# A change to a kernel

A Trainium2 kernel in raw Bass. Each change is traced through the code before it is run; then its result is given, and at the end why.

## The inputs

From the reference program:

~~~python
kernel_name = 'mk_prb_d1_jaxref_r4_7dc0e7'
~~~

The reference program's inputs, by name, type and shape:

~~~text
L0_attn_inputs_q: float32 [1, 4096, 256]
L0_attn_wq: float32 [256, 256]
L0_attn_bq: float32 [256]
L0_attn_aq: float32 [1]
L0_attn_wk: float32 [256, 256]
L0_attn_bk: float32 [256]
L0_attn_ak: float32 [1]
L0_attn_wv: float32 [256, 256]
L0_attn_bv: float32 [256]
L0_attn_av: float32 [1]
L0_attn_wo: float32 [256, 256]
L0_attn_bo: float32 [256]
L0_ffn_wqkv: float32 [2, 256, 1536]
L0_ffn_q_scale: float32 [2, 64]
L0_ffn_k_scale: float32 [2, 64]
L0_ffn_wo: float32 [2, 512, 256]
L0_ffn_ln_g: float32 [2, 256]
L0_ffn_ln_b: float32 [2, 256]
L0_ffn_w1: float32 [2, 256, 1364]
L0_ffn_b1: float32 [2, 1364]
L0_ffn_w2: float32 [2, 682, 256]
L0_ffn_b2: float32 [2, 256]
~~~

## The kernel

This version passes the check below. Parts that the changes do not touch are left out, as marked.

~~~python
from contextlib import ExitStack
import numpy as np
import concourse.bass as bass
from concourse import mybir
F32 = mybir.dt.float32
BF16 = mybir.dt.bfloat16
I32 = mybir.dt.int32
ALU = mybir.AluOpType
ACT = mybir.ActivationFunctionType
AX = mybir.AxisListType
P = 128
S, D = 4096, 256
T = S // P
DC = D // P
H, DH = 16, D // 16
VW = 32
EPS = 1e-5
G = 512
NG = S // G
Q_PARTS = (0, 0, 1, 1, 0, 2, 1, 2)
K_PARTS = (0, 1, 0, 1, 2, 0, 2, 1)
# ... lines 22 to 28 left out
    def after(self, *points):
        for p in points:
            if p is not None and p[2] > self.seen.get(p[0], 0):
                self.e.wait_ge(p[1], p[2])
                self.seen[p[0]] = p[2]
        return self.e
    def did(self, ins):
        self.n += 1
        ins.then_inc(self.sem, 1)
        return (self.name, self.sem, self.n)
# ... lines 39 to 44 left out
    def did(self, ins):
        self.n += 16
        ins.then_inc(self.sem, 16)
        return (self.name, self.sem, self.n)
class Machine:
# ... lines 50 to 55 left out
        self.sp = Engine(nc, ctx, nc.sync, "sp")
# ... lines 57 to 59 left out
    def stores(self, name):
        self.store_sems.append(Loads(self.nc, self.ctx, name))
        return self.store_sems[-1]
    def barrier(self):
        marks = [e.last() for e in (self.pe, self.act, self.dve, self.pool)]
        marks += [(s.name, s.sem, s.n) for s in self.store_sems]
        for e in (self.pe, self.act, self.dve, self.pool, self.sp):
# ... lines 67 to 88 stand in the diff
    t, n, r, pol = (sb("pow_" + k, [P, w], F32) for k in ("t", "n", "r", "pol"))
    bits = sb("pow_bits", [P, w], I32)
    ln2_hi = float(np.float32(0.693359375))
    ln2_lo = float(np.log(2.0) - 0.693359375)
# ... lines 93 to 95 left out
    dve.after(ready)
    step(dve.e.tensor_scalar(t[:, :], alpha, log_c, None, ALU.mult))
    step(dve.e.tensor_scalar(n[:, :], t[:, :], float(1.0 / np.log(2.0)), None, ALU.mult))
    step(dve.e.tensor_scalar(n[:, :], n[:, :], magic, None, ALU.add))
    step(dve.e.tensor_scalar(n[:, :], n[:, :], -magic, None, ALU.add))
    step(dve.e.scalar_tensor_tensor(out=r[:, :], in0=n[:, :], scalar=-ln2_hi, in1=t[:, :],
                                    op0=ALU.mult, op1=ALU.add))
    step(dve.e.scalar_tensor_tensor(out=r[:, :], in0=n[:, :], scalar=-ln2_lo, in1=r[:, :],
                                    op0=ALU.mult, op1=ALU.add))
    inverse_factorials = [1.0 / float(np.prod(np.arange(1, k + 1))) for k in range(8, 0, -1)]
    step(dve.e.tensor_scalar(pol[:, :], r[:, :], inverse_factorials[0], None, ALU.mult))
# ... lines 107 to 113 left out
def project(M, const, keep, dram):
    nc, pe, act, dve, pool, sp = M.nc, M.pe, M.act, M.dve, M.pool, M.sp
    ident, ones = const["ident"], const["ones"]
    with ExitStack() as ctx:
        def sb(name, shape, dt=F32):
            return ctx.enter_context(nc.sbuf_tensor(name, shape, dt))
        x = sb("x_tiles", [P, T, D])
        xT = sb("xn_T", [P, DC, S])
        w = {n: sb("w_" + n, [P, DC, D]) for n in "qkv"}
        wsq = {n: sb("wsq_" + n, [P, DC, D]) for n in "qkv"}
        bcol = {n: sb("b_" + n, [P, DC]) for n in "qk"}
        brow = sb("bv_row", [P, D])
        alpha = sb("alpha", [P, 3])
        scale = sb("yat_scale", [P, 3])
        sel = sb("head_select", [P, P // DH])
        wcol = sb("w_norm_cols", [P, 2 * DC])
        wrow = sb("wv_norm_row", [P, D])
        stats = sb("ln_stats", [P, T, 6])
        mv = sb("ln_mean_var", [P, T, 2])
        rstd, tmp, xsq = sb("ln_rstd", [P, T]), sb("ln_tmp", [P, T]), sb("x_norms", [P, T])
        sq_junk = sb("sq_junk", [P, 2, D])
        xsq_T = sb("xsq_T", [P, DC, G])
        xs = sb("x_norm_row", [P, G])
        dd = sb("dist_base", [P, 2, G])
        dsq = sb("dot_sq", [P, 2, G])
        den = sb("dist", [P, 2, G])
        y = sb("yat", [P, 2, G])
        ysq = sb("yat_sq", [P, 2, G])
        r1 = sb("split_rest", [P, 2, G])
        parts = [sb(f"part{i}", [P, 2, G], BF16) for i in range(3)]
        vaug = sb("values", [P, T, H, VW])
        ps = [ctx.enter_context(nc.psum_tensor(f"p1_ps{i}", [P, G], F32)) for i in range(8)]
        xload = []
        x_dram = dram["x"].rearrange("(t p) d -> p t d", p=P)
        for g in range(NG):
            xload.append(M.sems(f"x{g}"))
# ... lines 150 to 152 left out
        wl = M.sems("weights")
# ... lines 154 to 156 left out
        for n in "qk":
            for c in range(DC):
                wl.did(sp.e.dma_start(bcol[n][:, c:c + 1],
                                      dram["b" + n][c * P:(c + 1) * P].rearrange("(p a) -> p a", a=1)))
        weights = wl.did(sp.e.dma_start(brow[:, :], dram["bv"].partition_broadcast(P)))
        cleared = pool.did(pool.e.memset(sel[:, :], 1.0))
        pool.after(cleared)
        low = pool.did(pool.e.affine_select(out=sel[:, :], in_=sel[:, :], compare_op=ALU.is_ge, fill=0.0,
                                            base=0, pattern=[[-DH, P // DH]], channel_multiplier=1))
        pool.after(low)
        sel_ready = pool.did(pool.e.affine_select(out=sel[:, :], in_=sel[:, :], compare_op=ALU.is_ge,
                                                  fill=0.0, base=DH - 1, pattern=[[DH, P // DH]],
                                                  channel_multiplier=-1))
        for t in range(T):
            dve.after((xload[t // 4].name, xload[t // 4].sem, 16))
            st = dve.did(dve.e.bn_stats(stats[:, t, :], x[:, t, :]))
            if t:
                dve.after(prev)
                dve.e.bn_aggr(mv[:, t - 1, :], stats[:, t - 1, :])
            prev = st
        dve.after(prev)
# ... lines 178 to 184 stand in the diff
        normed, evac, normsq = [], [], []
        for t in range(T):
            normed.append(dve.did(dve.e.tensor_scalar(x[:, t, :], x[:, t, :], mv[:, t, 0:1],
                                                      rstd[:, t:t + 1], ALU.subtract, ALU.mult)))
        xn_store = M.stores("xn")
        for g in range(NG):
# ... lines 191 to 196 stand in the diff
                                          accum_out=xsq[:, t:t + 1]))
            normsq.append(xn)
        xn_norms = xn
        pe.after(const["ready"])
        for g in range(NG):
            for c in range(DC):
                i = (g * DC + c) % 2
                pe.after(evac[g * DC + c - 2] if g * DC + c >= 2 else None)
                for j in range(4):
                    pe.after(normed[4 * g + j])
                    tr = pe.e.transpose(ps[i][:, j * P:(j + 1) * P],
# ... lines 208 to 342 stand in the diff
    ident = const["ident"]
    half, quarter = keep["half"], keep["quarter"]
    Q4, Q2 = HALF // 4, HALF // 2
    def sb(name, shape, dt=F32):
        return ctx.enter_context(nc.sbuf_tensor(name, shape, dt))
# ... lines 348 to 350 left out
    va = [sb(f"head_values{i}", [P, T, VW]) for i in range(2)]
    p2 = [sb(f"pair{i}", [P, Q2]) for i in range(3)]
# ... lines 353 to 355 left out
    w = [sb(f"weights{i}", [P, S]) for i in range(NW)]
    pt = [sb(f"weights_T{i}", [P, G]) for i in range(3)]
# ... lines 358 to 365 left out
    NQ = sps[0].shape[1]
# ... lines 367 to 369 left out
    NT = len(tiles)
# ... lines 371 to 386 left out
    def scores(n, j):
# ... lines 388 to 391 left out
        for c in range(NQ // G):
            col = j * NQ + c * G
            mm = pe.e.matmul(buf[:, c * G:(c + 1) * G], qst[n % 4][:, :], kst[b][:, col:col + G],
# ... lines 395 to 408 left out
        done["den", k] = dve.did(dve.e.tensor_scalar(d, d, half[:, t, h:h + 1], 0.5 * EPS,
                                                     ALU.subtract, ALU.subtract))
# ... lines 411 to 413 left out
        done["p2", k] = pool.did(pool.e.tensor_tensor(pair[:, :], d[:, 0:Q2], d[:, Q2:HALF], ALU.mult))
# ... lines 415 to 419 left out
    def invert_pairs(k):
        pair, inv, inv4 = p2[k % 3], r2[k % 2], r4[k % 2]
# ... lines 422 to 436 left out
    def exponentials(n, i):
# ... lines 438 to 440 left out
        done["exp", n, i] = act.did(act.e.activation(o, o, ACT.Exp, bias=ntop[:, n % 4:n % 4 + 1],
                                                     scale=quarter[:, t, h:h + 1]))
# ... lines 443 to 453 left out
    def weigh(n, g):
        m = 8 * n + g
        pe.after(done["out_of", m], done.get(("raw", n - 2)))
        for j in range(4):
            keys = (4 * g + j) ^ (Q2 // P)
            mm = pe.e.matmul(ops[n % 2][j * VW:(j + 1) * VW, 0:P], va[(n // NT) % 2][:, keys, :],
# ... lines 460 to 473 left out
    def normalise(i):
        h, b = heads[i], i % 2
        dve.after(done["raw", (i + 1) * NT - 1], done.get(("scaled", i - 1)))
        rc = dve.did(dve.e.reciprocal(rsum[:, 0:NT], raw[b][:, 0:NT, DH]))
        dve.after(rc, done.get(("stored", i - 1)))
        done["scaled", i] = dve.did(dve.e.tensor_tensor(
            ho[:, 0:NT, :], raw[b][:, 0:NT, 0:DH],
            rsum[:, 0:NT].unsqueeze(2).broadcast_to([P, NT, DH]), ALU.mult))
# ... lines 482 to 490 left out
    part = pool.did(pool.e.memset(fold[:, :], 0.0))
    for j in range(P // VW):
        pool.after(part)
        part = pool.did(pool.e.affine_select(out=fold[:, :], in_=fold[:, :], compare_op=ALU.not_equal, fill=1.0,
# ... lines 495 to 542 left out
FH, FD = 8, 64
INNER = FH * FD
HID = int(D * 4 * 2 / 3)
FC = [(c, min(P, HID - c)) for c in range(0, HID, P)]
DEPTH = 2
WINDOW = 128
QK_SCALE = 8.0
MASKED = -3.0e38
def rope_tables():
# ... lines 552 to 559 left out
    scale = np.power(base[None, :], power[:, None]).astype(f)
    scale = np.concatenate([scale, scale], axis=-1)
    cos, sin = np.cos(freqs), np.sin(freqs)
    sign = np.where(np.arange(FD) < FD // 2, f(-1.0), f(1.0)).astype(f)
    return np.stack([cos * scale, sin * scale * sign, cos / scale, sin / scale * sign], axis=1).astype(f)
def feed_forward(M, const, dram, ctx, banks):
    nc, pe, act, dve, pool, sp = M.nc, M.pe, M.act, M.dve, M.pool, M.sp
    ident, ones = const["ident"], const["ones"]
    def sb(name, shape, dt=F32):
        return ctx.enter_context(nc.sbuf_tensor("f_" + name, shape, dt))
    wqkv = sb("wqkv", [P, DC, 3 * INNER])
    wo = sb("wo", [P, INNER // P, D])
    w1 = sb("w1", [P, DC, 2 * HID])
    w2 = sb("w2", [P, len(FC), D])
    b1 = sb("b1", [P, 2, len(FC)])
# ... lines 575 to 578 left out
    x = [sb(f"x{i}", [P, D]) for i in range(2)]
    rope0 = [sb(f"rope_in{i}", [P, 4, FD]) for i in range(2)]
    rope = sb("rope", [P, 4, FD])
    xT = [sb(f"xT{i}", [P, DC, P + 1]) for i in range(2)]
# ... lines 583 to 588 stand in the diff
    qT = sb("qT", [P, FH // 2, P])
    kT = [sb(f"kT{i}", [P, FH // 2, P]) for i in range(2)]
    s = sb("sim", [P, FH, 2 * WINDOW])
    top, ntop, rs, rsi = (sb(n, [P, FH]) for n in ("top", "ntop", "rs", "rsi"))
    x1 = [sb(f"x1_{i}", [P, D]) for i in range(2)]
    hs = sb("h_shift", [P, D // 2])
# ... lines 595 to 601 stand in the diff
    shift_sem = M.sems("f_shift")
    xs = [M.stores(f"f_x2_{i}") for i in range(2)]
    m = pool.did(pool.e.memset(mask[:, :], 0.0))
    pool.after(m)
# ... lines 606 to 612 left out
    bank_free = [[] for _ in banks]
    bank_at = [0]
    def bank():
        i = bank_at[0] % nb
        bank_at[0] += 1
        pe.after(*bank_free[i])
        bank_free[i] = []
        return i, banks[i]
    def free(i, *points):
        bank_free[i] = list(points)
# ... lines 623 to 627 left out
        for part in range(2):
# ... lines 629 to 636 left out
        for part in range(2):
# ... lines 638 to 648 left out
    stored = {}
# ... lines 650 to 658 left out
    weights = load_weights(0, [])
    load_window(0)
    prev = {}
    for i, (l, w) in enumerate(jobs):
        b, nbuf = i % 2, (i + 1) % 2
        if w == 0 and l:
            weights = load_weights(l, [pe.last(), act.last(), dve.last(), pool.last()])
            prev_win = {}
        cur = {}
        if i + 1 < len(jobs):
            load_window(i + 1)
        k, ps = bank()
        pe.after(loaded[i], const["ready"])
# ... lines 672 to 674 left out
        if w == 0:
            pool.after(prev.get("qkv2"))
            seam = pool.did(pool.e.memset(xT[b][:, 1, 0:1], 0.0))
        else:
            pool.after(prev["xT"], prev.get("qkv2"))
            seam = pool.did(pool.e.tensor_copy(xT[b][:, 1, 0:1], xT[nbuf][:, 1, P:P + 1]))
        pool.after(weights, loaded[i], prev.get("rotated"))
# ... lines 682 to 687 stand in the diff
        free(k, cur["xT"])
        cur["seam"] = seam
        yield
        def token_proj(part):
            k, ps = bank()
            pe.after(cur["xT"], seam, weights)
            for c in range(DC):
                src = xT[b][:, 0, 1:P + 1] if c == 0 else xT[b][:, 1, 0:P]
                mm = pe.e.matmul(ps[:, :], src, wqkv[:, c, part * INNER:(part + 1) * INNER],
                                 start=(c == 0), stop=(c == DC - 1))
# ... lines 698 to 704 stand in the diff
            sqd = act.did(act.e.activation(tmp[:, j, :], ps[:, :], ACT.Square))
            free(k, sqd)
        yield
# ... lines 708 to 713 stand in the diff
        yield
        dve.after(sqd)
        sm = dve.did(dve.e.tensor_reduce(ssq[:, :], tmp[:, :, :].rearrange("p j (h d) -> p (j h) d", d=FD), AX.X, ALU.add))
# ... lines 717 to 724 stand in the diff
            t3 = tmp[:, j, :].rearrange("p (h d) -> p h d", d=FD)
            eng.after(inv, got, sm, roped)
            n_ = eng.did(eng.e.tensor_tensor(q3, q3, rinv[:, j * FH:(j + 1) * FH].unsqueeze(2).broadcast_to([P, FH, FD]),
                                             ALU.mult))
            eng.after(n_)
# ... lines 730 to 732 left out
            eng.e.tensor_tensor(t3[:, :, 0:hf], q3[:, :, hf:FD], sinb[:, :, 0:hf], ALU.mult)
            t_ = eng.did(eng.e.tensor_tensor(t3[:, :, hf:FD], q3[:, :, 0:hf], sinb[:, :, hf:FD], ALU.mult))
            eng.after(t_)
            c_ = eng.did(eng.e.tensor_tensor(q3, q3, cosb, ALU.mult))
            eng.after(c_)
            rot.append(eng.did(eng.e.tensor_tensor(qk[:, j, :], qk[:, j, :], tmp[:, j, :], ALU.add)))
        yield
        turned = []
        for j in range(2):
            k, ps = bank()
            pe.after(rot[j])
            for c in range(FH // 2):
                tr = pe.e.transpose(ps[:, c * P:(c + 1) * P], qk[:, j, c * P:(c + 1) * P], ident[:, :])
            turned.append((k, ps, pe.did(tr)))
# ... lines 747 to 752 stand in the diff
            tdone = act.did(act.e.activation(dst[:, :, :], ps[:, :].rearrange("p (c n) -> p c n", n=P), ACT.Copy))
            free(k, tdone)
        cur["kT"] = tdone
        yield
        lo = WINDOW if w == 0 else 0
        for hp in range(0, FH // 2, 2):
            sims = [bank() for _ in range(2)]
            pe.after(tdone)
            for c in range(2):
                for e, (k, ps) in enumerate(sims):
                    r = slice(e * FD, (e + 1) * FD)
                    if w:
                        pe.e.matmul(ps[:, c * 2 * WINDOW:c * 2 * WINDOW + WINDOW], qT[r, hp + c, :],
                                    kT[nbuf][r, hp + c, :], start=True, stop=True)
                    mm = pe.e.matmul(ps[:, c * 2 * WINDOW + WINDOW:(c + 1) * 2 * WINDOW], qT[r, hp + c, :],
# ... lines 768 to 773 stand in the diff
                    out=s[:, 2 * hp + e:2 * hp + e + 3:2, lo:],
                    in0=ps[:, :].rearrange("p (c n) -> p c n", c=2)[:, :, lo:],
                    scalar=QK_SCALE, in1=mask[:, lo:].unsqueeze(1).broadcast_to([P, 2, 2 * WINDOW - lo]),
                    op0=ALU.mult, op1=ALU.add))
                free(k, masked)
            yield
        dve.after(masked, prev.get("exps"))
        mx = dve.did(dve.e.tensor_reduce(top[:, :], s[:, :, lo:], AX.X, ALU.max))
        dve.after(mx)
        nt = dve.did(dve.e.tensor_scalar(ntop[:, :], top[:, :], -1.0, None, ALU.mult))
        yield
        act.after(nt, prev.get("rsi"))
        for h in range(FH):
            cur["exps"] = ex = act.did(act.e.activation(s[:, h, lo:], s[:, h, lo:], ACT.Exp, bias=ntop[:, h:h + 1],
                                                        accum_out=rs[:, h:h + 1]))
        yield
        blocks = [(h, u) for h in range(FH) for u in ((0, 1) if w else (1,))]
        place = {}
        tfree = {}
        groups = [blocks[q:q + 4] for q in range(0, len(blocks), 4)]
        for q0 in range(0, len(groups), 2):
            pend = []
            for q in range(q0, min(q0 + 2, len(groups))):
                k, ps = bank()
                pe.after(ex)
                for z, (h, u) in enumerate(groups[q]):
                    tr = pe.e.transpose(ps[:, z * P:(z + 1) * P], s[:, h, u * P:(u + 1) * P], ident[:, :])
# ... lines 801 to 806 stand in the diff
                tdone = act.did(act.e.activation(sT[q][:, :], ps[:, :], ACT.Copy))
                free(k, tdone)
            yield
        k, ps = bank()
        pe.after(tdone, vdone, prev.get("vdone"))
        for h in range(FH):
            us = (0, 1) if w else (1,)
            for u in us:
                q, z = place[h, u]
                vv = v[nbuf] if u == 0 else v[b]
                mm = pe.e.matmul(ps[:, h * FD:(h + 1) * FD], sT[q][:, z * P:(z + 1) * P], vv[:, h * FD:(h + 1) * FD],
                                 start=(u == us[0]), stop=(u == us[-1]))
        cur["pv"] = cur["v_free"] = pv = pe.did(mm)
        cur["vdone"] = vdone
# ... lines 821 to 826 stand in the diff
                                         rsi[:, :].unsqueeze(2).broadcast_to([P, FH, FD]), ALU.mult))
        free(k, od)
        yield
        k, ps = bank()
        pe.after(od)
        for c in range(INNER // P):
# ... lines 833 to 838 stand in the diff
        yield
        k, ps = bank()
        pe.after(otd, weights)
# ... lines 842 to 847 stand in the diff
        free(k, x1d)
        free_x[i] = x1d
        sp.after(x1d, prev.get("normed"))
        shift_sem.did(sp.e.dma_start(hs[1:P, :], x1[b][0:P - 1, D // 2:D]))
        if w == 0:
            pool.after(prev.get("normed"))
# ... lines 854 to 858 left out
        yield
        dve.after(shifted, z, x1d, prev.get("agg"))
        dve.e.bn_stats(st[:, 0, :], x1[b][:, 0:D // 2])
        bs = dve.did(dve.e.bn_stats(st[:, 1, :], hs[:, :]))
        dve.after(bs)
        cur["agg"] = ag = dve.did(dve.e.bn_aggr(mv[:, :], st[:, :, :]))
# ... lines 865 to 872 stand in the diff
                                                         ALU.subtract, ALU.mult))
        yield
        k, ps = bank()
        pe.after(hd)
        for c in range(DC):
# ... lines 878 to 921 stand in the diff
        free(k, xd)
        sp.after(xd)
        stored[l, w] = xs[b].did(sp.e.dma_start(x_out[l][w * P:(w + 1) * P, :], x2[b][:, :]))
        cur["x1_free2"] = shifted
        prev = cur
        yield
def finish_all(M, const, dram):
    nc, pe, act, dve, pool, sp = M.nc, M.pe, M.act, M.dve, M.pool, M.sp
    with ExitStack() as ctx:
        def sb(name, shape, dt=F32):
            return ctx.enter_context(nc.sbuf_tensor("o_" + name, shape, dt))
# ... lines 933 to 935 left out
        hT = [sb(f"hT{i}", [P, DC * P]) for i in range(2)]
        pt = [ctx.enter_context(nc.psum_tensor(f"o_t{i}", [P, G], F32)) for i in range(2)]
        po = [ctx.enter_context(nc.psum_tensor(f"o_o{i}", [P, G], F32)) for i in range(2)]
# ... lines 939 to 942 left out
        weights = wl.did(sp.e.dma_start(bo[:, :], dram["bo"].partition_broadcast(P)))
        loaded, stored, turned, tdone, proj, d1 = {}, {}, {}, {}, {}, {}
# ... lines 945 to 951 left out
        for t in range(T):
# ... lines 953 to 956 left out
            for c in range(DC):
                tr = pe.e.transpose(pt[t % 2][:, c * P:(c + 1) * P], xa[b][:, 0, c * P:(c + 1) * P], const["ident"][:, :])
            turned[t] = pe.did(tr)
            act.after(turned[t], proj.get(t - 2))
            tdone[t] = act.did(act.e.activation(hT[t % 2][:, :], pt[t % 2][:, 0:DC * P], ACT.Copy))
            pe.after(tdone[t], d1.get(t - 2), weights)
            for c in range(DC):
                mm = pe.e.matmul(po[t % 2][:, 0:D], hT[t % 2][:, c * P:(c + 1) * P], wo[:, c, :],
                                 start=(c == 0), stop=(c == DC - 1))
            proj[t] = pe.did(mm)
            dve.after(proj[t], weights, loaded[t])
            d1[t] = dve.did(dve.e.tensor_tensor(xa[b][:, 0, :], po[t % 2][:, 0:D], bo[:, :], ALU.add))
            dve.after(d1[t])
            d2 = dve.did(dve.e.tensor_tensor(xa[b][:, 0, :], xa[b][:, 0, :], xa[b][:, 1, :], ALU.add))
            dve.after(d2)
            d3 = dve.did(dve.e.tensor_tensor(xa[b][:, 0, :], xa[b][:, 0, :], xa[b][:, 2, :], ALU.add))
# ... lines 973 to 979 stand in the diff
        ident = ctx.enter_context(nc.sbuf_tensor("ident", [P, P], F32))
        ones = ctx.enter_context(nc.sbuf_tensor("ones", [P, P], F32))
        cleared = M.pool.did(M.pool.e.memset(ident[:, :], 0.0))
        M.pool.e.memset(ones[:, :], 1.0)
        M.pool.after(cleared)
        ready = M.pool.did(M.pool.e.affine_select(out=ident[:, :], in_=ident[:, :], compare_op=ALU.not_equal,
                                                  fill=1.0, base=0, pattern=[[-1, P]], channel_multiplier=1))
        const = {"ident": ident, "ones": ones, "ready": ready}
        with ExitStack() as both:
            keep = {k: both.enter_context(nc.sbuf_tensor("norms_" + k, [P, T, H], F32)) for k in ("half", "quarter")}
            project(M, const, keep, dram)
            def banks(name, n, cols=G):
                return [both.enter_context(nc.psum_tensor(f"{name}_ps{i}", [P, cols], F32)) for i in range(n)]
            psum = {"scores": banks("scores", 2), "turn": banks("turn", 2),
                    "out": banks("out", 2)}
            second = feed_forward(M, const, dram, both, banks("second", 2))
            attend(M, const, keep, dram, psum, both, second, PACE)
            for _ in second:
# ... lines 998 to 1007 left out
def kernel(**inputs):
# ... lines 1009 to 1011 left out
    arrays, dram = {}, {}
# ... lines 1013 to 1016 left out
    for name, a in arrays.items():
        dram[name[3:]] = nc.dram_tensor(name, a.shape, F32, kind="ExternalInput").ap()
    for name, (shape, dt) in _SCRATCH.items():
        dram[name] = nc.dram_tensor("scratch_" + name, shape, dt, kind="Internal").ap()
    dram["out"] = nc.dram_tensor("out", (S, D), F32, kind="ExternalOutput").ap()
# ... lines 1022 to 1024 left out
~~~

## The check

Each version is built for the chip and then run in the instruction-level simulator with its race detector on. The run must end, and the outputs must be finite and agree with the reference within bounds. A version can fail by a data race, a semaphore race, a deadlock, NaN or inf, wrong values, a read of memory that it has not written, or a refusal by the build. The simulator fills memory that was never written with NaN and refuses most reads of bytes that still belong to an earlier tile.

## Change 1, to the kernel above

~~~diff
--- before.py
+++ after.py
@@ -67,22 +67,19 @@
             e.after(*marks)
 def row_of(ap, n):
     return ap.rearrange("(a n) -> a n", a=1).broadcast_to([P, n])
-def newton_rsqrt(M, out, var, tmp, ready):
-    dve, act = M.dve, M.act
-    dve.after(ready)
-    inv = dve.did(dve.e.reciprocal(tmp, var))
-    yield
-    act.after(inv)
-    rough = act.did(act.e.activation(out, tmp, ACT.Sqrt))
-    yield
-    dve.after(rough)
-    sq = dve.did(dve.e.tensor_tensor(tmp, out, out, ALU.mult))
-    dve.after(sq)
-    vy2 = dve.did(dve.e.tensor_tensor(tmp, tmp, var, ALU.mult))
-    dve.after(vy2)
-    corr = dve.did(dve.e.tensor_scalar(tmp, tmp, -0.5, 1.5, ALU.mult, ALU.add))
-    dve.after(corr)
-    yield dve.did(dve.e.tensor_tensor(out, out, tmp, ALU.mult))
+def rsqrt(eng, out, var, tmp, ready):
+    eng.after(ready)
+    point = eng.did(eng.e.tensor_scalar(out.bitcast(I32), var.bitcast(I32), -0.5, float(0x5F3759DF),
+                                        ALU.mult, ALU.add))
+    for _ in range(4):
+        for o, i, other in ((tmp, out, var), (tmp, tmp, out)):
+            eng.after(point)
+            point = eng.did(eng.e.tensor_tensor(o, i, other, ALU.mult))
+        eng.after(point)
+        point = eng.did(eng.e.tensor_scalar(tmp, tmp, -0.5, 1.5, ALU.mult, ALU.add))
+        eng.after(point)
+        point = eng.did(eng.e.tensor_tensor(out, out, tmp, ALU.mult))
+    return point
 def power_of_constant(M, sb, out, alpha, log_c, ready):
     dve = M.dve
     w = out.shape[1]
@@ -178,7 +175,7 @@
         agg = dve.did(dve.e.bn_aggr(mv[:, T - 1, :], stats[:, T - 1, :]))
         dve.after(agg)
         ve = dve.did(dve.e.tensor_scalar(mv[:, :, 1], mv[:, :, 1], EPS, None, ALU.add))
-        *_, rs = newton_rsqrt(M, rstd[:, :], mv[:, :, 1], tmp[:, :], ve)
+        rs = rsqrt(pool, rstd[:, :], mv[:, :, 1], tmp[:, :], ve)
         yat = power_of_constant(M, sb, scale[:, :], alpha[:, :],
                                 float(np.log(np.sqrt(np.float32(D)) / np.log(np.float32(1 + D)))), weights)
         dve.after(rs)
@@ -191,6 +188,23 @@
             sp.after(normed[4 * g + 3])
             xn_store.did(sp.e.dma_start(dram["xn"].rearrange("(t p) d -> p t d", p=P)[:, 4 * g:4 * g + 4, :],
                                         x[:, 4 * g:4 * g + 4, :]))
+        act.after(weights)
+        for n in "qkv":
+            sqd = act.did(act.e.activation(wsq[n][:, :, :], w[n][:, :, :], ACT.Square))
+        pe.after(sqd)
+        for i, n in enumerate("qk"):
+            for c in range(DC):
+                for kc in range(DC):
+                    mm = pe.e.matmul(ps[2][:, 16 * (i * DC + c):16 * (i * DC + c) + 1], wsq[n][:, kc, c * P:(c + 1) * P],
+                                     ones[:, 0:1], start=(kc == 0), stop=(kc == DC - 1))
+        for kc in range(DC):
+            mm = pe.e.matmul(ps[3][:, 0:D], ones[:, :], wsq["v"][:, kc, :], start=(kc == 0), stop=(kc == DC - 1))
+        sums = pe.did(mm)
+        dve.after(sums)
+        dve.e.tensor_scalar(wcol[:, :], ps[2][:, 0:64:16], EPS, None, ALU.add)
+        wsum = dve.did(dve.e.tensor_scalar(wrow[:, :], ps[3][:, 0:D], EPS, None, ALU.add))
+        dve.after(yat)
+        bvs = dve.did(dve.e.tensor_scalar(brow[:, :], brow[:, :], scale[:, 2:3], None, ALU.mult))
         for t in range(T):
             act.after(normed[t], normsq[t - 2] if t >= 2 else None)
             xn = act.did(act.e.activation(sq_junk[:, t % 2, :], x[:, t, :], ACT.Square,
@@ -208,135 +222,167 @@
                                         x[:, 4 * g + j, c * P:(c + 1) * P], ident[:, :])
                 act.after(pe.did(tr))
                 evac.append(act.did(act.e.activation(xT[:, c, g * G:(g + 1) * G], ps[i][:, :], ACT.Copy)))
-        act.after(weights)
-        for n in "qkv":
-            sqd = act.did(act.e.activation(wsq[n][:, :, :], w[n][:, :, :], ACT.Square))
-        pe.after(sqd)
-        for i, n in enumerate("qk"):
-            for c in range(DC):
-                for kc in range(DC):
-                    mm = pe.e.matmul(ps[2][:, 16 * (i * DC + c):16 * (i * DC + c) + 1], wsq[n][:, kc, c * P:(c + 1) * P],
-                                     ones[:, 0:1], start=(kc == 0), stop=(kc == DC - 1))
-        for kc in range(DC):
-            mm = pe.e.matmul(ps[3][:, 0:D], ones[:, :], wsq["v"][:, kc, :], start=(kc == 0), stop=(kc == DC - 1))
-        sums = pe.did(mm)
-        dve.after(sums)
-        dve.e.tensor_scalar(wcol[:, :], ps[2][:, 0:64:16], EPS, None, ALU.add)
-        wsum = dve.did(dve.e.tensor_scalar(wrow[:, :], ps[3][:, 0:D], EPS, None, ALU.add))
-        dve.after(yat)
-        bvs = dve.did(dve.e.tensor_scalar(brow[:, :], brow[:, :], scale[:, 2:3], None, ALU.mult))
-        part_order = {"q": Q_PARTS, "k": K_PARTS}
-        norm_ps = ps[7]
-        nsum_all = keep["half"]
-        hist = []
-        part_stores = [M.stores(f"parts{b}") for b in range(2)]
-        xs_done = None
-        norm_used = None
-        for g in range(NG):
-            cols = slice(g * G, (g + 1) * G)
-            act.after(evac[g * DC + DC - 1], xs_done)
-            xq = act.did(act.e.activation(xsq_T[:, :, :], xT[:, :, cols], ACT.Square))
-            pe.after(xq, sums, wsum if g == 0 else hist[-1]["dd"])
-            for kc in range(DC):
-                mm = pe.e.matmul(ps[2][:, :], ones[:, :], xsq_T[:, kc, :], start=(kc == 0), stop=(kc == DC - 1))
-            xs_done = pe.did(mm)
-            for i, n in enumerate("qk"):
-                for c in range(DC):
-                    k = len(hist)
-                    b = k % 2
-                    old = hist[k - 2] if k >= 2 else {}
-                    cur = {}
-                    hist.append(cur)
-                    pe.after(old.get("den"), old.get("dsq"), evac[g * DC + DC - 1], weights)
-                    for kc in range(DC):
-                        mm = pe.e.matmul(ps[b][:, :], w[n][:, kc, c * P:(c + 1) * P], xT[:, kc, cols],
-                                         start=(kc == 0), stop=(kc == DC - 1))
-                    dot = pe.did(mm)
-                    act.after(xs_done, wsum, old.get("den"))
-                    cur["dd"] = act.did(act.e.activation(dd[:, b, :], ps[2][:, :], ACT.Identity,
-                                                         bias=wcol[:, i * DC + c:i * DC + c + 1]))
-                    act.after(dot, old.get("y0"))
-                    cur["dsq"] = act.did(act.e.activation(dsq[:, b, :], ps[b][:, :], ACT.Square))
-                    dve.after(dot, cur["dd"], cur["dsq"])
-                    cur["den"] = dve.did(dve.e.scalar_tensor_tensor(
-                        out=den[:, b, :], in0=ps[b][:, :], scalar=-2.0, in1=dd[:, b, :],
-                        op0=ALU.mult, op1=ALU.add))
-                    dve.after(cur["den"])
-                    rc = dve.did(dve.e.reciprocal(den[:, b, :], den[:, b, :]))
-                    dve.after(rc, cur["dsq"], old.get("ysq"))
-                    cur["y0"] = dve.did(dve.e.tensor_tensor(y[:, b, :], dsq[:, b, :], den[:, b, :], ALU.mult))
-                    dve.after(cur["y0"], yat)
-                    yd = dve.did(dve.e.tensor_scalar(y[:, b, :], y[:, b, :], bcol[n][:, c:c + 1],
-                                                     scale[:, i:i + 1], ALU.add, ALU.mult))
-                    dve.after(yd, old.get("stored"))
-                    p0 = dve.did(dve.e.tensor_copy(parts[0][:, b, :], y[:, b, :]))
-                    dve.after(p0)
-                    d0 = dve.did(dve.e.tensor_tensor(r1[:, b, :], y[:, b, :], parts[0][:, b, :], ALU.subtract))
-                    dve.after(d0)
-                    p1 = dve.did(dve.e.tensor_copy(parts[1][:, b, :], r1[:, b, :]))
-                    dve.after(p1)
-                    p2 = dve.did(dve.e.tensor_tensor(parts[2][:, b, :], r1[:, b, :], parts[1][:, b, :],
-                                                     ALU.subtract))
-                    sp.after(p2)
-                    stack = dram[n + "stack"]
-                    hpc = P // DH
-                    for blk, part in enumerate(part_order[n]):
-                        st = part_stores[b].did(sp.e.dma_start(
-                            stack[c * hpc:(c + 1) * hpc, blk * DH:(blk + 1) * DH, cols],
-                            parts[part][:, b, :]))
-                    cur["stored"] = st
-                    act.after(yd, old.get("norms"))
-                    cur["ysq"] = act.did(act.e.activation(ysq[:, b, :], y[:, b, :], ACT.Square))
-                    pe.after(cur["ysq"], sel_ready, norm_used if i == 0 and c == 0 else None)
-                    for j in range(4):
-                        col = (i * 4 + j) * H + c * hpc
-                        mm = pe.e.matmul(norm_ps[:, col:col + hpc], ysq[:, b, j * P:(j + 1) * P], sel[:, :],
-                                         start=True, stop=True)
-                    cur["norms"] = pe.did(mm)
-            nsum = nsum_all[:, 4 * g:4 * g + 4, :]
-            qk_norms = norm_ps[:, 0:8 * H].rearrange("p (i t h) -> p i t h", i=2, h=H)
-            dve.after(cur["norms"])
-            qn = dve.did(dve.e.tensor_copy(nsum, qk_norms[:, 0]))
-            dve.after(qn)
-            norm_used = dve.did(dve.e.tensor_tensor(nsum, nsum, qk_norms[:, 1], ALU.add))
-        dve.after(norm_used)
-        quarter = dve.did(dve.e.tensor_scalar(keep["quarter"][:, :, :], nsum_all[:, :, :], EPS, 0.25, ALU.add, ALU.mult))
-        dve.after(quarter)
-        dve.did(dve.e.tensor_scalar(nsum_all[:, :, :], nsum_all[:, :, :], 0.5, None, ALU.mult))
         zeros = pool.did(pool.e.memset(vaug[:, :, :, DH + 1:VW], 0.0))
         ones_col = pool.did(pool.e.memset(vaug[:, :, :, DH:DH + 1], 1.0))
         vh = []
-        tail = hist[-1]
-        for t in range(T):
+        def value_dots(t):
             b = t % 2
-            old = vh[t - 2] if t >= 2 else {"y": tail["den"], "sq": tail["dsq"], "y0": tail["y0"]}
+            old = vh[t - 2] if t >= 2 else {}
             cur = {}
             vh.append(cur)
-            pe.after(old["y"], old["sq"], hist[-2]["den"], hist[-2]["dsq"])
+            pe.after(old.get("y"), old.get("sq"), evac[-1], weights)
             for kc in range(DC):
                 mm = pe.e.matmul(ps[b][:, 0:D], xT[:, kc, t * P:(t + 1) * P], w["v"][:, kc, :],
                                  start=(kc == 0), stop=(kc == DC - 1))
-            dot = pe.did(mm)
-            act.after(dot, old["y0"])
+            cur["dot"] = pe.did(mm)
+            act.after(cur["dot"], old.get("y0"))
             cur["sq"] = act.did(act.e.activation(dsq[:, b, 0:D], ps[b][:, 0:D], ACT.Square))
-            dve.after(dot, cur["sq"], wsum, xn_norms)
+        value_dots(0)
+        for t in range(T):
+            b, cur = t % 2, vh[t]
+            if t + 1 < T:
+                value_dots(t + 1)
+            dve.after(cur["dot"], cur["sq"], wsum, xn_norms, vh[t - 2]["y0"] if t >= 2 else None)
             cur["y"] = dve.did(dve.e.scalar_tensor_tensor(out=den[:, b, 0:D], in0=ps[b][:, 0:D], scalar=-2.0,
                                                           in1=wrow[:, :], op0=ALU.mult, op1=ALU.add))
             dve.after(cur["y"])
             dv = dve.did(dve.e.tensor_scalar(den[:, b, 0:D], den[:, b, 0:D], xsq[:, t:t + 1], None, ALU.add))
             dve.after(dv)
             rc = dve.did(dve.e.reciprocal(den[:, b, 0:D], den[:, b, 0:D]))
-            dve.after(rc, cur["sq"])
-            cur["y0"] = dve.did(dve.e.tensor_tensor(y[:, b, 0:D], dsq[:, b, 0:D], den[:, b, 0:D], ALU.mult))
-            dve.after(cur["y0"], bvs)
-            vd = dve.did(dve.e.scalar_tensor_tensor(
-                out=vaug[:, t, :, 0:DH], in0=y[:, b, 0:D].rearrange("p (h d) -> p h d", h=H),
-                scalar=scale[:, 2:3], in1=brow[:, :].rearrange("p (h d) -> p h d", h=H),
+            pool.after(rc, cur["sq"], vh[t - 2]["v"] if t >= 2 else None)
+            cur["y0"] = pool.did(pool.e.tensor_tensor(y[:, b, 0:D], dsq[:, b, 0:D], den[:, b, 0:D], ALU.mult))
+            pool.after(cur["y0"], bvs)
+            scaled = pool.did(pool.e.tensor_scalar(y[:, b, 0:D], y[:, b, 0:D], scale[:, 2:3], None, ALU.mult))
+            pool.after(scaled)
+            cur["v"] = vd = pool.did(pool.e.tensor_tensor(
+                vaug[:, t, :, 0:DH], y[:, b, 0:D].rearrange("p (h d) -> p h d", h=H),
+                brow[:, :].rearrange("p (h d) -> p h d", h=H), ALU.add))
+        vstore = M.stores("values")
+        def store_values(h):
+            sp.after(vd, ones_col)
+            vstore.did(sp.e.dma_start(dram["values"][h].rearrange("p (t d) -> p t d", t=T), vaug[:, :, h, :]))
+        valued = {"den": vh[-1]["y"], "dsq": vh[-1]["sq"], "y0": vh[-1]["y0"], "ysq": vh[-1]["v"]}
+        part_order = {"q": Q_PARTS, "k": K_PARTS}
+        norm_ps = ps[7]
+        nsum_all = keep["half"]
+        hist = []
+        part_stores = [M.stores(f"parts{b}") for b in range(2)]
+        xs_done = norm_used = None
+        hpc = P // DH
+        dot_ps = [ps[i] for i in (0, 1, 4, 5)]
+        def dots(k):
+            g, i, n, c = blocks[k]
+            cols = slice(g * G, (g + 1) * G)
+            cur = {}
+            hist.append(cur)
+            old = hist[k - 4] if k >= 4 else valued
+            pe.after(old["den"], old["dsq"], evac[g * DC + DC - 1], weights)
+            for kc in range(DC):
+                mm = pe.e.matmul(dot_ps[k % 4][:, :], w[n][:, kc, c * P:(c + 1) * P], xT[:, kc, cols],
+                                 start=(kc == 0), stop=(kc == DC - 1))
+            cur["dot"] = pe.did(mm)
+        def squares(k):
+            nonlocal xs_done
+            g, i, n, c = blocks[k]
+            b = k % 2
+            old = hist[k - 2] if k >= 2 else valued
+            cur = hist[k]
+            if i == 0 and c == 0:
+                act.after(xs_done)
+                xq = act.did(act.e.activation(xsq_T[:, :, :], xT[:, :, g * G:(g + 1) * G], ACT.Square))
+                pe.after(xq, sums, wsum, hist[k - 1]["dd"] if k else None)
+                for kc in range(DC):
+                    mm = pe.e.matmul(ps[2][:, :], ones[:, :], xsq_T[:, kc, :], start=(kc == 0), stop=(kc == DC - 1))
+                xs_done = pe.did(mm)
+            act.after(cur["dot"], old["y0"])
+            cur["dsq"] = act.did(act.e.activation(dsq[:, b, :], dot_ps[k % 4][:, :], ACT.Square))
+            act.after(xs_done, wsum, old["den"])
+            cur["dd"] = act.did(act.e.activation(dd[:, b, :], ps[2][:, :], ACT.Identity,
+                                                 bias=wcol[:, i * DC + c:i * DC + c + 1]))
+        def distance(k):
+            b, cur = k % 2, hist[k]
+            dve.after(cur["dot"], cur["dd"], cur["dsq"], (hist[k - 2] if k >= 2 else valued)["y0"])
+            cur["den"] = dve.did(dve.e.scalar_tensor_tensor(
+                out=den[:, b, :], in0=dot_ps[k % 4][:, :], scalar=-2.0, in1=dd[:, b, :],
                 op0=ALU.mult, op1=ALU.add))
-        sp.after(vd, ones_col)
-        vstore = M.stores("values")
-        for h in range(H):
-            vstore.did(sp.e.dma_start(dram["values"][h].rearrange("p (t d) -> p t d", t=T), vaug[:, :, h, :]))
+        def quotient(k):
+            g, i, n, c = blocks[k]
+            b, cur = k % 2, hist[k]
+            old = hist[k - 2] if k >= 2 else valued
+            dve.after(cur["den"])
+            rc = dve.did(dve.e.reciprocal(den[:, b, :], den[:, b, :]))
+            dve.after(rc, cur["dsq"], old.get("ysq"), old.get("rest0"))
+            cur["y0"] = dve.did(dve.e.tensor_tensor(y[:, b, :], dsq[:, b, :], den[:, b, :], ALU.mult))
+            dve.after(cur["y0"], yat)
+            cur["y"] = dve.did(dve.e.tensor_scalar(y[:, b, :], y[:, b, :], bcol[n][:, c:c + 1],
+                                                   scale[:, i:i + 1], ALU.add, ALU.mult))
+        def split_high(k):
+            b, cur = k % 2, hist[k]
+            act.after(cur["y"], hist[k - 2]["stored"] if k >= 2 else None)
+            p0 = act.did(act.e.activation(parts[0][:, b, :], y[:, b, :], ACT.Copy))
+            pool.after(p0, hist[k - 2]["low"] if k >= 2 else None)
+            cur["rest0"] = pool.did(pool.e.tensor_tensor(r1[:, b, :], y[:, b, :], parts[0][:, b, :], ALU.subtract))
+        def split_low(k):
+            g, i, n, c = blocks[k]
+            b, cur = k % 2, hist[k]
+            cols = slice(g * G, (g + 1) * G)
+            act.after(cur["rest0"])
+            p1 = act.did(act.e.activation(parts[1][:, b, :], r1[:, b, :], ACT.Copy))
+            pool.after(p1, hist[k - 2]["stored"] if k >= 2 else None)
+            cur["low"] = pool.did(pool.e.tensor_tensor(parts[2][:, b, :], r1[:, b, :], parts[1][:, b, :],
+                                                       ALU.subtract))
+            sp.after(cur["low"])
+            for blk, part in enumerate(part_order[n]):
+                cur["stored"] = part_stores[b].did(sp.e.dma_start(
+                    dram[n + "stack"][c * hpc:(c + 1) * hpc, blk * DH:(blk + 1) * DH, cols],
+                    parts[part][:, b, :]))
+        def norms(k):
+            g, i, n, c = blocks[k]
+            b, cur = k % 2, hist[k]
+            act.after(cur["y"], hist[k - 2]["norms"] if k >= 2 else None)
+            cur["ysq"] = act.did(act.e.activation(ysq[:, b, :], y[:, b, :], ACT.Square))
+            pe.after(cur["ysq"], sel_ready, norm_used if i == 0 and c == 0 else None)
+            for j in range(4):
+                col = (i * 4 + j) * H + c * hpc
+                mm = pe.e.matmul(norm_ps[:, col:col + hpc], ysq[:, b, j * P:(j + 1) * P], sel[:, :],
+                                 start=True, stop=True)
+            cur["norms"] = pe.did(mm)
+        def norm_sums(k):
+            nonlocal norm_used
+            g, i, n, c = blocks[k]
+            if i == 1 and c == DC - 1:
+                nsum = nsum_all[:, 4 * g:4 * g + 4, :]
+                qk_norms = norm_ps[:, 0:8 * H].rearrange("p (i t h) -> p i t h", i=2, h=H)
+                dve.after(hist[k]["norms"])
+                qn = dve.did(dve.e.tensor_copy(nsum, qk_norms[:, 0]))
+                dve.after(qn)
+                norm_used = dve.did(dve.e.tensor_tensor(nsum, nsum, qk_norms[:, 1], ALU.add))
+        blocks = [(g, i, n, c) for g in range(NG) for i, n in enumerate("qk") for c in range(DC)]
+        for k in range(2):
+            dots(k)
+        squares(0)
+        for k in range(len(blocks)):
+            distance(k)
+            if k % 2 == 0:
+                store_values(k // 2)
+            if k + 2 < len(blocks):
+                dots(k + 2)
+            if k + 1 < len(blocks):
+                squares(k + 1)
+            if k:
+                norms(k - 1)
+                split_low(k - 1)
+            quotient(k)
+            if k:
+                norm_sums(k - 1)
+            split_high(k)
+        norms(len(blocks) - 1)
+        norm_sums(len(blocks) - 1)
+        split_low(len(blocks) - 1)
+        dve.after(norm_used)
+        quarter = dve.did(dve.e.tensor_scalar(keep["quarter"][:, :, :], nsum_all[:, :, :], EPS, 0.25, ALU.add, ALU.mult))
+        dve.after(quarter)
+        dve.did(dve.e.tensor_scalar(nsum_all[:, :, :], nsum_all[:, :, :], 0.5, None, ALU.mult))
         M.barrier()
 def attend(M, const, keep, dram, psum, ctx, beside=None, pace=0, heads=range(H), tiles=range(T)):
     nc, pe, act, dve, pool, sp = M.nc, M.pe, M.act, M.dve, M.pool, M.sp
@@ -583,6 +629,7 @@
     shared = sb("shared", [P, 4, G])
     qk, tmp = shared[:, 0:2, :], shared[:, 2:4, :]
     sT = [shared[:, i, :] for i in range(4)]
+    gel = shared[:, 0:2, :].rearrange("p a (q n) -> p (a q) n", n=P)
     o, oT = shared[:, 0, :], shared[:, 1, :].rearrange("p (c n) -> p c n", n=P)
     v = [sb(f"v{i}", [P, INNER]) for i in range(2)]
     ssq, rinv, rtmp = sb("ssq", [P, 2 * FH]), sb("rinv", [P, 2 * FH]), sb("rtmp", [P, 2 * FH])
@@ -595,7 +642,7 @@
     st, mv = sb("ln_stats", [P, 2, 6]), sb("ln_mv", [P, 2])
     lr, lt = sb("ln_rstd", [P, 1]), sb("ln_tmp", [P, 1])
     hn, hT = sb("hn", [P, D]), sb("hT", [P, DC, P])
-    gel, hh = sb("gelu", [P, 2, P]), sb("hidden", [P, len(FC), P])
+    hh = sb("hidden", [P, len(FC), P])
     x2 = [sb(f"x2_{i}", [P, D]) for i in range(2)]
     wl = M.sems("f_weights")
     xl = [M.sems(f"f_x{i}") for i in range(2)]
@@ -682,6 +729,7 @@
         roped = pool.did(pool.e.tensor_tensor(rope[:, :, :], rope0[b][:, :, :], qks[:, :, :], ALU.mult))
         free_rope[i] = roped
         yield
+        yield
         act.after(turned, prev.get("qkv2"), prev.get("seam"))
         cur["xT"] = act.did(act.e.activation(xT[b][:, :, 1:P + 1], ps[:, 0:DC * P].rearrange("p (c n) -> p c n", c=DC),
                                              ACT.Copy))
@@ -698,7 +746,8 @@
             return k, ps, pe.did(mm)
         kq = [token_proj(0), token_proj(1)]
         yield
-        act.after(prev.get("proj"))
+        yield
+        act.after(prev.get("proj"), prev.get("gated"))
         for j, (k, ps, mm) in enumerate(kq):
             act.after(mm)
             got = act.did(act.e.activation(qk[:, j, :], ps[:, :], ACT.Copy))
@@ -708,6 +757,7 @@
         kv = token_proj(2)
         cur["qkv2"] = kv[2]
         yield
+        yield
         act.after(kv[2], prev.get("v_free"))
         vdone = act.did(act.e.activation(v[b][:, :], kv[1][:, :], ACT.Copy))
         free(kv[0], vdone)
@@ -717,8 +767,9 @@
         dve.after(sm)
         cl = dve.did(dve.e.tensor_scalar(ssq[:, :], ssq[:, :], 1e-24, None, ALU.max))
         yield
-        for inv in newton_rsqrt(M, rinv[:, :], ssq[:, :], rtmp[:, :], cl):
-            yield
+        inv = rsqrt(pool, rinv[:, :], ssq[:, :], rtmp[:, :], cl)
+        yield
+        yield
         rot = []
         for j, eng in ((0, dve), (1, pool)):
             q3 = qk[:, j, :].rearrange("p (h d) -> p h d", d=FD)
@@ -747,6 +798,7 @@
         cur["rotated"] = rot[1]
         pool.after(rot[0])
         yield
+        yield
         for j, dst in ((0, qT), (1, kT[b])):
             k, ps, tr = turned[j]
             act.after(tr, prev.get("sims"))
@@ -768,6 +820,7 @@
                                      kT[b][r, hp + c, :], start=True, stop=True)
             cur["sims"] = mm = pe.did(mm)
             yield
+            yield
             for e, (k, ps) in enumerate(sims):
                 dve.after(mm, mask_ready, prev.get("s_free"))
                 masked = dve.did(dve.e.scalar_tensor_tensor(
@@ -801,6 +854,7 @@
                     place[h, u] = (q, z)
                 pend.append((q, k, ps, pe.did(tr)))
             cur["s_free"] = pend[-1][3]
+            yield
             yield
             for q, k, ps, tr in pend:
                 act.after(tr, prev.get("proj"), turned[1][2])
@@ -821,6 +875,7 @@
         dve.after(ex)
         cur["rsi"] = rsd = dve.did(dve.e.reciprocal(rsi[:, :], rs[:, :]))
         yield
+        yield
         dve.after(pv, rsd)
         od = dve.did(dve.e.tensor_tensor(o[:, :].rearrange("p (h d) -> p h d", d=FD),
                                          ps[:, :].rearrange("p (h d) -> p h d", d=FD),
@@ -833,6 +888,7 @@
             tr = pe.e.transpose(ps[:, c * P:(c + 1) * P], o[:, c * P:(c + 1) * P], ident[:, :])
         cur["o_free"] = tr_ = pe.did(tr)
         yield
+        yield
         act.after(tr_, pv)
         otd = act.did(act.e.activation(oT[:, :, :], ps[:, :].rearrange("p (c n) -> p c n", n=P), ACT.Copy))
         free(k, otd)
@@ -842,6 +898,7 @@
         for c in range(INNER // P):
             mm = pe.e.matmul(ps[:, 0:D], oT[:, c, :], wo[:, c, :], start=(c == 0), stop=(c == INNER // P - 1))
         cur["proj"] = proj = pe.did(mm)
+        yield
         yield
         dve.after(proj, loaded[i], prev.get("x1_free2"), prev.get("x2"))
         cur["x1"] = x1d = dve.did(dve.e.tensor_tensor(x1[b][:, :], ps[:, 0:D], x[b][:, :], ALU.add))
@@ -865,8 +922,9 @@
         dve.after(ag)
         ve = dve.did(dve.e.tensor_scalar(mv[:, 1:2], mv[:, 1:2], EPS, None, ALU.add))
         yield
-        for r in newton_rsqrt(M, lr[:, :], mv[:, 1:2], lt[:, :], ve):
-            yield
+        r = rsqrt(pool, lr[:, :], mv[:, 1:2], lt[:, :], ve)
+        yield
+        yield
         dve.after(r, prev.get("hn_free"))
         dve.e.tensor_scalar(hn[:, 0:D // 2], x1[b][:, 0:D // 2], mv[:, 0:1], lr[:, :], ALU.subtract, ALU.mult)
         cur["normed"] = hd = dve.did(dve.e.tensor_scalar(hn[:, D // 2:D], hs[:, :], mv[:, 0:1], lr[:, :],
@@ -878,44 +936,66 @@
             tr = pe.e.transpose(ps[:, c * P:(c + 1) * P], hn[:, c * P:(c + 1) * P], ident[:, :])
         cur["hn_free"] = tr_ = pe.did(tr)
         yield
+        yield
         act.after(tr_, weights, prev.get("up"))
         for c in range(DC):
             htd = act.did(act.e.activation(hT[:, c, :], ps[:, c * P:(c + 1) * P], ACT.Identity,
                                            bias=lgb[:, 1, c:c + 1], scale=lgb[:, 0, c:c + 1]))
         free(k, htd)
         yield
-        for q in range(0, len(FC), 2):
-            k, ps = bank()
-            pe.after(htd)
-            for z in range(2):
-                c0, mc = FC[q + z]
-                for part in range(2):
-                    col = (2 * z + part) * P
-                    for c in range(DC):
-                        mm = pe.e.matmul(ps[0:mc, col:col + P], w1[:, c, part * HID + c0:part * HID + c0 + mc],
-                                         hT[:, c, :], start=(c == 0), stop=(c == DC - 1))
-            cur["up"] = up = pe.did(mm)
-            yield
-            act.after(up, weights, cur.get("gated"), prev.get("gated"))
-            for z in range(2):
-                c0, mc = FC[q + z]
-                ge = act.did(act.e.activation(gel[0:mc, z, :], ps[0:mc, (2 * z + 1) * P:(2 * z + 2) * P], ACT.Gelu,
-                                              bias=b1[0:mc, 1, q + z:q + z + 1]))
-            yield
-            dve.after(ge, prev.get("down"))
-            for z in range(2):
-                c0, mc = FC[q + z]
-                gd = dve.did(dve.e.scalar_tensor_tensor(
-                    out=hh[0:mc, q + z, :], in0=ps[0:mc, 2 * z * P:(2 * z + 1) * P],
-                    scalar=b1[0:mc, 0, q + z:q + z + 1], in1=gel[0:mc, z, :], op0=ALU.add, op1=ALU.mult))
-            cur["gated"] = gd
-            free(k, gd)
+        def up(ps, at, part, q):
+            c0, mc = FC[q]
+            for c in range(DC):
+                mm = pe.e.matmul(ps[0:mc, at * P:(at + 1) * P], w1[:, c, part * HID + c0:part * HID + c0 + mc],
+                                 hT[:, c, :], start=(c == 0), stop=(c == DC - 1))
+            return mm
+        per = G // P
+        (ka, pa), (kb, pb) = bank(), bank()
+        pe.after(htd)
+        for q in range(len(FC)):
+            up(*((pa, q) if q < per else (pb, q - per)), 1, q)
+        early = range(2 * per - len(FC))
+        for q in early:
+            mm = up(pb, len(FC) - per + q, 0, q)
+        gates = pe.did(mm)
+        yield
+        yield
+        act.after(gates, cur["proj"], weights)
+        for q, (c0, mc) in enumerate(FC):
+            ps, at = (pa, q) if q < per else (pb, q - per)
+            ge = act.did(act.e.activation(gel[0:mc, q, :], ps[0:mc, at * P:(at + 1) * P], ACT.Gelu,
+                                          bias=b1[0:mc, 1, q:q + 1]))
+            if q == per - 1:
+                free(ka, ge)
+        yield
+        k, ps = bank()
+        for q in range(len(early), len(FC)):
+            mm = up(ps, q - len(early), 0, q)
+        cur["up"] = late = pe.did(mm)
+        yield
+        yield
+        def gate(ps, at, q):
+            c0, mc = FC[q]
+            return dve.did(dve.e.scalar_tensor_tensor(
+                out=hh[0:mc, q, :], in0=ps[0:mc, at * P:(at + 1) * P], scalar=b1[0:mc, 0, q:q + 1],
+                in1=gel[0:mc, q, :], op0=ALU.add, op1=ALU.mult))
+        dve.after(ge, prev.get("down"))
+        for q in early:
+            gd = gate(pb, len(FC) - per + q, q)
+        free(kb, gd)
+        yield
+        dve.after(late)
+        for q in range(len(early), len(FC)):
+            gd = gate(ps, q - len(early), q)
+        cur["gated"] = gd
+        free(k, gd)
         yield
         k, ps = bank()
         pe.after(gd)
         for c, (c0, mc) in enumerate(FC):
             pe.e.matmul(ps[:, 0:D], hh[0:mc, c, :], w2[0:mc, c, :], start=(c == 0), stop=False)
         cur["down"] = dn = pe.did(pe.e.matmul(ps[:, 0:D], ones[0:1, :], b2[0:1, :], start=False, stop=True))
+        yield
         yield
         dve.after(dn, stored.get(jobs[i - 2] if i >= 2 else None))
         cur["x2"] = xd = dve.did(dve.e.tensor_tensor(x2[b][:, :], ps[:, 0:D], x1[b][:, :], ALU.add))
@@ -973,7 +1053,7 @@
             sp.after(d3)
             stored[t] = ol[b].did(sp.e.dma_start(dram["out"][t * P:(t + 1) * P, :], xa[b][:, 0, :]))
         M.barrier()
-PACE = 0.705
+PACE = 0.876
 def build(nc, dram):
     with ExitStack() as ctx:
         M = Machine(nc, ctx)
~~~

### Trace

1. The hunks in order.
 - `newton_rsqrt` (DVE and ACT) becomes `rsqrt(eng, ...)`, run on the Pool engine with an int32 bitcast seed and four Newton steps.
 - LayerNorm in `project` calls `rsqrt(pool, rstd, mv[:, :, 1], tmp, ve)`.
 - The weight-norm block (`wsq`, `ps[2]`, `ps[3]`, `wcol`, `wrow`, `brow`) moves from after the transposes to before the `normsq` loop.
 - The q/k blocks and the value loop are reordered and pipelined: banks 0, 1, 4, 5 for dots, 2 for norms, 7 for head norms; ACT and Pool take over part splitting and the value finish.
 - In `feed_forward`, `gel` becomes a view of `shared[:, 0:2, :]`, and `f_gelu` goes.
 - Extra `yield`s; `prev.get("gated")` is added to the `qk` write.
 - `rsqrt(pool, ...)` serves `rinv` and `lr`.
 - The feed-forward up projection is regrouped over three bank turns.
 - `PACE` goes from 0.705 to 0.876.

2. `rsqrt` arithmetic. The seed is `-0.5 * bits + 0x5F3759DF`, written through `out.bitcast(I32)`. For var = 1.0 the bits are 1065353216, so the seed is about 1.0648e9, a float near 0.97. Float32 arithmetic rounds at about 64 units there, which is a tiny relative error. Each trip forms out·var, then ·out, then 1.5 − 0.5·that, then out·that. Four trips converge. With `ssq` clamped to 1e-24, out is near 1e12 and out·var near 1e-12, so nothing overflows. All operands are SBUF, which Pool can reach.

3. `rsqrt` ordering. Every Pool step has `eng.after(point)` on the previous step, which meets the Trainium skill's GPSIMD warning that successive Pool instructions need a wait. Could Pool overwrite `rinv` while DVE still reads the previous window's value? `ready` is `cl`, a later DVE count than that window's `n_`, so the count covers the read. `lr` is covered in the same way by `ve`, which follows `hd`. `rtmp`, `lt` and the LayerNorm `tmp` are touched only on Pool here. This place closes.

4. The moved weight-norm block. `act.after(weights)` then the three Square activations; `weights` is the last DMA count on one semaphore, so all of `w` has landed. Then `pe.after(sqd)` and matmuls such as `wsq[n][:, kc, c * P:(c + 1) * P], ones[:, 0:1]` into `ps[2]`, and `ones[:, :], wsq["v"][:, kc, :]` into `ps[3]`. The operands are `wsq` (ACT) and `ones` (Pool).

5. Who writes `ones`, and what orders PE after that? The build has `M.pool.e.memset(ones[:, :], 1.0)` with no increment of its own, then `ready = M.pool.did(...affine_select(out=ident...))`. The only PE wait for it in `project` is `pe.after(const["ready"])`. Before the change that line stood ahead of the weight-norm matmuls. Now the order is: `pe.after(sqd)`, eight column matmuls, two row matmuls, the `normsq` loop, `xn_norms = xn`, then `pe.after(const["ready"])`. The matmuls that read `ones` are issued before the wait.

6. Can another edge supply the order? `sqd` is the third ACT Square, and the one printed wait ahead of it is `weights`. ACT's `act.after(normed[t], ...)` comes after the moved block. The old `newton_rsqrt` made ACT wait for a DVE point, but that is gone, and it carried no Pool edge either. `rs` is now a Pool point and its count does cover `ready`, but the waiter is DVE through `dve.after(rs)`; PE waits for no DVE point until later. The weight DMAs come from `sp`; the lines printed between construction and `wl` show no `sp` wait on Pool (lines 150-156 are partly left out, and nothing printed suggests one). There is no `M.barrier()` between the memset and `project`: `build` goes from `const` into `keep` and `project`. `power_of_constant` takes `dve` and supplies nothing to ACT.

7. So the Pool memset of `ones` and the PE read of `ones` are unordered. The Trainium skill's architecture page states that engines run in parallel with only semaphores between them. In time the memset is at the head of Pool's queue and the PE read waits for weight DMAs, so the values read are probably right; the missing edge is the fault, and a race detector sees it regardless of the luck of timing.

8. Value loop. At t = 2, `value_dots(2)` runs during trip 1 and waits `vh[0]` `y` and `sq` before rewriting bank 0, and `y0` of t = 0 before `dsq[:, 0]`. DVE rewrites `den[:, 0]` after `vh[0]["y0"]`; Pool rewrites `y[:, 0]` after `vh[0]["v"]`. `evac[-1]` covers the transposes' use of banks 0 and 1. These close.

9. q/k pipeline, 32 blocks. At k = 2: `dots(4)` reuses bank `ps[0]` after `hist[0]["den"]` and `["dsq"]`. `distance(2)` waits `hist[0]["y0"]`; `quotient(2)` waits `ysq` and `rest0` of 0, and `rest0` itself follows the ACT copy. `parts[0]` waits `hist[0]["stored"]`; `parts[1]` is written later on ACT, whose queue has already waited that count. `r1` waits `low`, which followed `p1`. ACT and DVE never read a dot bank together, since DVE waits `dsq`. For g = 1, `norms(4)` runs in trip 5, after `norm_sums(3)` in trip 4 has set `norm_used`. `store_values(k // 2)` covers heads 0 to 15. At k = 31 `dots` and `squares` are skipped. No cycle appears: each wait names a point already issued.

10. Feed-forward. HID = 682 gives six chunks, the last 42 wide; `per` = 4, so `pa` holds gates 0-3, `pb` gates 4-5 at slots 0-1, and the `early` ups 0-1 at slots 2-3. The third `bank()` reuses `ka`, freed by the fourth Gelu, and holds ups 2-5 in slots 0-3. `gel` has eight slots over `qk`/`o`/`oT`; Gelu waits `cur["proj"]`, the last reader of `oT`, and the next `qk` write waits `prev["gated"]`. DVE reads `pb` after `ge`. These close.

11. Weighing. Steps 2, 3 and 8 to 10 hold. The one open place is step 5: the ten matmuls that read `ones` ahead of `pe.after(const["ready"])`. It does not depend on the schedule and comes early in the run, before any output. The forecast is a data race on `ones` between the Pool memset and PE; the small room for a pass is an ordering edge in unseen lines.

Verdict before the run: it fails with a data race (chance of passing: 10 in 100).

### Result

The version failed with a data race.

~~~text
RaceCondition: Single-core race (core 0)
READ(ones) without proper synchronization with prior op WRITE(ones) which is Pool instruction #6, but this READ is only synchronized with Pool instructions through #4.
Prior Instruction I-50 :  PL Memset out=[dt.float32@ones_set:[[128, 128], [1, 128]]] mode=Const constant=1065353216 
Current Instruction I-309 :  PE Matmult wait:S[done_act]>=3 out=[dt.float32@p1_ps2_set:[[512, 128], [1, 1]]] in=[dt.float32@ones_set:[[128, 128], [1, 1]], dt.float32@wsq_q_set:[[512, 128], [1, 128]]] start_tensor_calc=True stop_tensor_calc=False tile_size=(128, 128) tile_position=(0, 0) 
  Fi
~~~

## Trying a fix

Step 5 found this: PE instruction I-309 reads `ones` into `p1_ps2` behind only `S[done_act]>=3`, the `sqd` wait, while the Pool memset I-50 is Pool instruction #6 and PE is covered only through #4. Both matmul loops need `const["ready"]` ahead of them.

~~~diff
--- before.py
+++ after.py
@@ -192,5 +192,5 @@
         for n in "qkv":
             sqd = act.did(act.e.activation(wsq[n][:, :, :], w[n][:, :, :], ACT.Square))
-        pe.after(sqd)
+        pe.after(sqd, const["ready"])
         for i, n in enumerate("qk"):
             for c in range(DC):
~~~

The `affine_select` behind `ready` follows the memset of `ones` in Pool's queue, and its count covered later reads of `ones` in the passing version. Waiting for it before the first weight-norm matmul covers the `qk` and `v` loops together. Pool reaches that point without waiting for PE, so no cycle arises. The remaining risk is a second fault in the large reordering of `project` or the regrouped feed-forward, which this early race would have hidden. Chance of passing: 82 in 100.

The patched version passed the check.

The run confirms that one added wait removes the race and that no second fault shows in the simulator; the patched version was not run on a chip. It proves no single hunk, since none was tried alone. The patch cures the fault with the one missing order and keeps every part of the change. The later `pe.after(const["ready"])` now adds no wait, because `after` skips a count already seen. The printed lines show no other place to mend.

## Why change 1 failed

The deciding rule is the Trainium skill's architecture page: engines run in parallel and only semaphores order them. `M.pool.e.memset(ones[:, :], 1.0)` raises no semaphore itself; its order is carried by the later `affine_select` whose point is `const["ready"]`.

In the passing kernel the block came after the transposes, so `pe.after(const["ready"])` had already been issued on the PE.

Per the skill's GPSIMD page, each Q7 core works in order and an instruction completes when all eight cores have, so the `affine_select` completion likely also covers the memset.

Change 1 issues the ten matmuls that read `ones` ahead of that wait, and no other edge orders them after the memset, so the hazard exists on a chip. Whether stale values would be read is unsettled (not run): the memset is short and early, and the matmul sits behind the weight loads.

The trace in hindsight. The forecast was right. Step 5 decided it, and step 6, which looked for another edge, holds. Recounted: eight column and two row matmuls, 32 q/k blocks, and six feed-forward chunks ending at 42 rows all hold.

Step 6 leaned on left-out lines around the weight loads; the message now confirms that they add no Pool order that reaches the memset. Step 7's view that values are "probably right" is a guess about timing and is not run. Step 3 words the Pool warning too widely: the page's warning is about a Pool instruction that reads partitions that a different core wrote in the preceding one, not about every two; the waits in `rsqrt` are there, so its conclusion stands. The trace named no second fault, and the patched version passed, which supports the closings in steps 2, 3 and 8 to 10 in the simulator.

To carry over. When a block is moved earlier on an engine's queue, list every buffer it reads or writes and check that a wait, or another chain of order, still puts it after each earlier conflicting access, above all for constants whose wait was made once, further down.
